# A change to a kernel

A Trainium2 kernel in raw Bass. Each change is traced through the code before it is run; then its result is given, and at the end why.

## The inputs

From the reference program:

~~~python
kernel_name = 'mk_flamingo_gated_d1_seqx_r4_7e499d'
~~~

The reference program's inputs, by name, type and shape:

~~~text
x: float32 [16, 128, 512]
ctx_2048: float32 [16, 128, 512]
g_xattn: float32 [1]
g_ffn: float32 [1]
L0_xattn_gamma: float32 []
L0_ffn_down_w: float32 [512, 256]
L0_ffn_down_b: float32 [256]
L0_ffn_up_w: float32 [256, 512]
L0_ffn_up_b: float32 [512]
L0_ffn_router_w: float32 [512, 8]
L0_ffn_router_b: float32 [8]
L0_ffn_shared_w1: float32 [256, 256]
L0_ffn_shared_b1: float32 [256]
L0_ffn_shared_w2: float32 [256, 256]
L0_ffn_shared_b2: float32 [256]
L0_ffn_core_w: float32 [512, 512]
L0_ffn_core_b: float32 [512]
L0_ffn_e0_w1: float32 [256, 256]
L0_ffn_e0_b1: float32 [256]
L0_ffn_e0_w2: float32 [256, 256]
L0_ffn_e0_b2: float32 [256]
L0_ffn_e1_w1: float32 [256, 512]
L0_ffn_e1_b1: float32 [512]
L0_ffn_e1_w2: float32 [512, 256]
L0_ffn_e1_b2: float32 [256]
L0_ffn_e2_w1: float32 [256, 768]
L0_ffn_e2_b1: float32 [768]
L0_ffn_e2_w2: float32 [768, 256]
L0_ffn_e2_b2: float32 [256]
L0_ffn_e3_w1: float32 [256, 1024]
L0_ffn_e3_b1: float32 [1024]
L0_ffn_e3_w2: float32 [1024, 256]
L0_ffn_e3_b2: float32 [256]
L0_ffn_e4_w1: float32 [256, 256]
L0_ffn_e4_b1: float32 [256]
L0_ffn_e4_w2: float32 [256, 256]
L0_ffn_e4_b2: float32 [256]
L0_ffn_e5_w1: float32 [256, 512]
L0_ffn_e5_b1: float32 [512]
L0_ffn_e5_w2: float32 [512, 256]
L0_ffn_e5_b2: float32 [256]
L0_ffn_e6_w1: float32 [256, 768]
L0_ffn_e6_b1: float32 [768]
L0_ffn_e6_w2: float32 [768, 256]
L0_ffn_e6_b2: float32 [256]
L0_ffn_e7_w1: float32 [256, 1024]
L0_ffn_e7_b1: float32 [1024]
L0_ffn_e7_w2: float32 [1024, 256]
L0_ffn_e7_b2: float32 [256]
~~~

## The kernel

This version passes the check below. Parts that the changes do not touch are left out, as marked.

~~~python
from contextlib import ExitStack
import numpy as np
import concourse.bass as bass
from concourse import mybir
F32 = mybir.dt.float32
F16 = mybir.dt.float16
U32 = mybir.dt.uint32
I32 = mybir.dt.int32
ALU = mybir.AluOpType
ACT = mybir.ActivationFunctionType
AX = mybir.AxisListType
P = 128
B, D, L = 16, 128, 512
NH, DH = 8, 16
QUADS = NH // 2
LB = L // P
# ... lines 17 to 19 left out
E = len(HID)
LAT = 256
# ... lines 22 to 24 left out
FIRST = [sum(TILES[:e]) for e in range(E + 1)]
# ... lines 26 to 29 left out
C_CORE = C_DOWN + LB * LAT
C_UP = C_CORE + LB * L
NCOL = C_UP + 2 * L
WCH = NCOL // B
# ... lines 34 to 37 left out
K_ID, K_M1, K_M2, K_ME, K_MO, K_PH, K_IOTA, K_COST, K_E = 0, 128, 256, 384, 385, 386, 388, 396, 428
NCONST = 460
G4 = 4
NG = B // G4
BLK = 256
ROWS = B * D
REGION = ROWS + BLK
DUMP = E * REGION
# ... lines 46 to 54 stand in the diff
    def __init__(self, sem, step=1):
        self.sem, self.step, self.value, self.at = sem, step, 0, {}
    def plan(self, *key, n=1):
        self.value += self.step * n
        self.at[key] = self.value
class Clock:
# ... lines 61 to 63 left out
    def wait(self, tally, *key, apart=False):
        if key not in tally.at:
            assert self.turn is None and key[0] < 0
            return
        v = tally.at[key]
        if self.turn is not None:
            later = (key[0] + self.period,) + key[1:]
            v = v + self.turn * (tally.at[later] - v)
            if apart or self.apart:
                v = self.eng.to_reg(v)
                self.eng.wait_ge(self.setup.sem, self.setup.value)
        self.eng.wait_ge(tally.sem, v)
# ... lines 76 to 96 left out
def half_columns(b1):
    cols = []
    for e in range(E):
        for s in range(HALVES[e]):
            both = np.zeros((P, 8), np.float32)
            n = min(4, TILES[e] - 4 * s)
            both[:, :n] = b1[e][:, 4 * s:4 * s + n]
            both[:, 4:4 + n] = 1
            cols.append(both)
    return cols
def constants():
# ... lines 108 to 116 stand in the diff
    c[:, K_IOTA:K_IOTA + E] = np.arange(E)
# ... lines 118 to 125 stand in the diff
    d[:, K2_ID:K2_ID + B] = 2 * (P * np.arange(B) + np.arange(P)[:, None])
    d[:, K2_DUMP:K2_DUMP + 2] = 2 * (ROWS + P * np.arange(2) + np.arange(P)[:, None])
    packed = [e + 8 * (HALVES[e] - 1) + 16 * HBASE[e] + 256 * FIRST[e] for e in range(E)]
    d[:, K2_PACK:K2_PACK + E] = np.diff([0] + packed)
    return c
def program(nc, x, ctx_kv, gx, gf, gamma, wall, bcol, b2, rw, rb, upb, coreb, const, ones, out):
    x1s = nc.dram_tensor("x1_rows", [B, P, L], F32, kind="Internal").ap()
    us = nc.dram_tensor("u_rows", [B, P, L], F32, kind="Internal").ap()
    sq = nc.dram_tensor("q_scratch", [B, P, PARTS, L], F16, kind="Internal").ap()
    sk = nc.dram_tensor("k_scratch", [B, P, PARTS, L], F16, kind="Internal").ap()
    sd = nc.dram_tensor("den_scratch", [B, 2, NH, L], F32, kind="Internal").ap()
    with ExitStack() as whole:
        ps = lambda n, s, c: c.enter_context(nc.psum_tensor(n, s, F32))
        sb = lambda n, s, d=F32, c=whole: c.enter_context(nc.sbuf_tensor(n, s, d))
        sem = lambda n: whole.enter_context(nc.semaphore(n))
# ... lines 141 to 143 left out
            "X": sb("X", [P, G4, L]), "XA": sb("XA", [P, G4, L]), "u": sb("u", [P, G4, L]),
# ... lines 145 to 164 left out
def attention(nc, c, keep, sb, ps, sem, x, ctx_kv, gx, gf, gamma, wall, const, ones, x1s, us, sq, sk, sd):
    cst, whi, wlo, gate = keep["cst"], keep["whi"], keep["wlo"], keep["gate"]
    ident = cst[:, K_ID:K_ID + P]
    A = lambda n, s, d=F32: sb(n, s, d, c)
    X, XA, u = keep["X"], keep["XA"], keep["u"]
# ... lines 170 to 175 left out
        own = [A(f"{n}{i}", [P, 2, QUADS // 2, L], F16) for n in ("QS", "KS")]
# ... lines 177 to 182 left out
    QS, KS, VT = zip(*pair)
# ... lines 184 to 199 left out
    T = lambda n, step=1: Tally(sem(n), step)
# ... lines 201 to 209 left out
    t_max, t_dve, t_pool = T("dve_max"), T("dve_small"), T("pool")
    t_cst.plan("all")
    STEPS, BEHIND = 8, 7
    def pe_jobs(w):
        jobs = []
        for s in range(STEPS):
            t, n = divmod(STEPS * w + s - BEHIND, STEPS)
            before, m = divmod(STEPS * w + s - BEHIND - 1, STEPS)
# ... lines 218 to 306 left out
    def sync(sp, tail):
        def stack(ck, b, g, side):
            scr, dst, stored = ((sq, QS[b % 2], t_sq), (sk, KS[b % 2], t_sk))[side]
            ck.wait(stored, b)
            ck.wait(t_ring, b - 2, "st", 4 * g + 3, 3)
            for a in range(2):
                src = scr[ck.index(b)].rearrange("(n a g d) r q -> g a (d r) n q", a=2, g=2, d=DH)[g, a]
# ... lines 314 to 328 left out
        def body(ck, w):
# ... lines 330 to 359 left out
            if b < B:
                for side in ((0, 1) if w < 0 else (1, 0)):
                    scr, hl, high, t_, last = ((sq, qhl, 0, t_sq, "ql"), (sk, khl, 1, t_sk, "kl"))[side]
# ... lines 363 to 401 left out
        over_windows(sp, body, tail, apart=True)
    def tensor(pe, tail):
# ... lines 404 to 408 left out
        def body(ck, w):
            if w < 0:
                return
            for kind, b, *rest in pe_jobs(w):
# ... lines 413 to 423 left out
                elif kind == "st":
                    s, j = rest
                    g, lb = s // 4, s % 4
# ... lines 427 to 435 left out
                elif kind == "pv":
                    s, half = rest
                    g, lb = s // 4, s % 4
# ... lines 439 to 457 left out
                else:
# ... lines 459 to 463 left out
                    for n in range(2):
                        lb = 2 * a + n
# ... lines 466 to 468 left out
    def scalar(act, tail):
# ... lines 470 to 481 left out
        def body(ck, w):
            if w < 0:
                return
            row = sums = None
            for kind, b, *rest in pe_jobs(w):
# ... lines 487 to 489 left out
                if kind == "pv":
                    s, half = rest
                    if s % 4 == 3 and half == 1:
                        sums = b, s
                    continue
                key = (b, kind, *rest)
                bank = ring[place[key] % 3]
                ck.wait(t_ring, *key)
                if kind == "st":
# ... lines 499 to 502 left out
                    if row:
                        max_row(ck, *row)
                        row = None
                    if sums:
                        value_sums(ck, *sums)
                        sums = None
                elif kind == "m":
# ... lines 510 to 512 left out
                    row = b, g
                    if w == 0:
                        max_row(ck, *row)
                        row = None
                else:
                    a, = rest
                    src = bank[:, 0:2 * P].rearrange("p (l j g d) -> p l g j d", l=2, g=2, d=DH)
# ... lines 520 to 568 left out
    def gpsimd(pool, tail):
# ... lines 570 to 572 left out
        def job(ck, b, what):
# ... lines 574 to 640 left out
            elif what == "wlo":
                ck.wait(t_pool, b, "whi")
                cols = bass.ds(ck.index(b) * WCH, WCH)
# ... lines 644 to 688 left out
    def scores_read(eng):
        eng.wait_ge(t_max.sem, t_max.value)
# ... lines 691 to 693 left out
def ffn(nc, c, keep, sb, ps, sem, ends, x1s, us, bcol, b2, rw, rb, upb, coreb, const, out):
    cst, whi, wlo, gate = keep["cst"], keep["whi"], keep["wlo"], keep["gate"]
    ident = cst[:, K_ID:K_ID + P]
    A = lambda n, s, d=F32: sb(n, s, d, c)
    X, XA, u = keep["X"], keep["XA"], keep["u"]
# ... lines 699 to 702 left out
    uh, ul = A("uh", [P, LB, L], F16), A("ul", [P, LB, L], F16)
    bc, b2s, rws, rbb, tb, lp, gb, zs, Z = (keep[n] for n in ("bc", "b2s", "rws", "rbb", "tb", "lp", "gb", "zs", "Z"))
    uf = A("uf", [P, LB, L])
    gbs = u[:, :, :].rearrange("p t q -> p (t q)").bitcast(F16)
    gbh, gbl = (gbs[:, k * NT * 32:(k + 1) * NT * 32].rearrange("p (n c) -> p n c", c=32) for k in range(2))
# ... lines 708 to 721 stand in the diff
    bcur = A("bcur", [P, 2, 8])
    meta = [A(f"meta{i}", [P, 2, META]) for i in range(4)]
    gcur, to = A("gcur", [P, 4, 2]), A("to", [P, 2, 2], U32)
    tmp = [v[:, :, :].rearrange("p k q -> p (k q)") for v in (uh, ul)]
    wide_, wide2 = (v.bitcast(F32)[:, 0:NJ * E].rearrange("p (j e) -> p j e", e=E) for v in tmp)
    tr = tmp[0].bitcast(F32)[:, NJ * E:NJ * (E + 3)].rearrange("p (n j) -> p n j", n=3)
    ti = tmp[1].bitcast(I32)[:, NJ * E:NJ * (E + 6)].rearrange("p (n j) -> p n j", n=6)
    sah_of = lambda r, i: sah[i] if i or r else lp[:, :].bitcast(F16)[:, 0:L]
    row_of = lambda r, i: rows[i] if i < 2 or r else firsts[i - 2]
    sah = [b2s[:, :].bitcast(F16), A("sah1", [P, L], F16)[:, :]]
    sal = [A(f"sal{i}", [P, L], F16)[:, :] for i in range(2)]
    rows = [A(f"rows{i}", [P, ROW // 2])[:, :].bitcast(F16) for i in range(2)]
    guh, gul = A("guh", [P, LB, L], F16), A("gul", [P, LB, L], F16)
    XB = A("XB", [P, G4, L])
    ysb = [A(f"ysb{i}", [P, 2, LAT]) for i in range(2)]
    acc = A("acc", [P, B, LAT])
# ... lines 738 to 740 left out
    sa = [y[:, :, :].rearrange("p a c -> p (a c)") for y in ysb]
# ... lines 742 to 753 left out
    Y = [ps(f"Y{i}", [P, G4, LAT], c) for i in range(2)]
    EH = [ps(f"EH{i}", [P, 2, L], c) for i in range(2)]
    H = [EH[i // 2][:, i % 2, :] for i in range(4)]
    N = [Y[i // 2][:, 2 * (i % 2):2 * (i % 2) + 2, :].rearrange("p t q -> p (t q)") for i in range(4)]
    RT = [Y[1][:, 2 * i:2 * i + 2, :].rearrange("p t q -> p (t q)").bitcast(F16) for i in range(2)]
    EY = [Y[1][:, 2 * i:2 * i + 2, :] for i in range(2)]
    T = lambda n, step=1: Tally(sem(n), step)
# ... lines 761 to 765 left out
    t_pe, t_act, t_dve, t_pool = T("f_pe"), T("f_act"), T("f_dve"), T("f_pool")
    t_sc = [T(f"scatter_out{i}", 16) for i in range(G4)]
    t_zr = T("zero_rows", 16)
# ... lines 769 to 775 left out
    R_ = lambda names: [("r", n) for n in names]
    route_a = [f"max{t}" for t in range(G4)] + [f"idx{t}" for t in range(G4)] + ["ef", "m1", "m2", "ms", "cs", "ca"]
    route_p = ["psum", "prcp", "q2", "p2s", "dz"]
    route_b = ["rk", "p1", "p2", "sl", "su"]
    route_c = ["e1", "g1", "g2", "G1", "G2", "Gi", "G"]
    tables = ["nf", "nz", "ni", "nb", "H", "c1", "c2", "c3", "ex", "dx", "A", "M1", "r1", "M2", "r2", "pki", "D", "valid",
              "e", "h", "t", "f", "b", "sub", "ro0", "ro1", "ro2", "ro", "wo0", "wo", "bo0", "bo"]
    four = lambda name: [(name, k) for k in range(4)]
    def seq(engine, r):
        cur = lambda ops: [(r, *o) for o in ops if r < NG]
# ... lines 786 to 822 stand in the diff
    for name, tally in ENGINES:
        for o in [o for r in BODIES for o in seq(name, r)]:
            if o[1] != "sc":
                tally.plan(*o)
    for r in range(NG):
# ... lines 828 to 846 left out
    bank = lambda *o: N[early[o]] if o in early else H[place[o] % 4]
# ... lines 848 to 898 left out
    t_z, t_zd, t_zp = T("f_z"), T("f_zd"), T("f_zp")
    def wait(eng, tally, *key):
        tally, key = moved.get((tally, key), (tally, key))
        if key in tally.at:
            eng.wait_ge(tally.sem, tally.at[key])
        else:
            assert key[0] in (-1, NG) or key[0] == "C" and key[1] < 0, key
    def sync(sp):
# ... lines 907 to 937 left out
        def rest():
# ... lines 939 to 943 left out
            def sums(r):
                wait(sp, t_act, r, "acc", 1)
                sp.dma_start(by_token[:, G4 * r:G4 * r + G4, 0, :], acc[:, G4 * r:G4 * r + G4, :]).then_inc(t_as.sem, 16)
            blocks = lambda d: d.rearrange("(a p) c -> p a c", p=P)
            def fillers():
                wait(sp, t_dve, NG - 1, "r", "nz")
                for e in range(E):
                    v = sp.value_load(nz[0:1, e:e + 1], min_val=e * REGION, max_val=e * REGION + ROWS)
                    sp.dma_start(blocks(gsc[bass.ds(v, BLK), :]), blank).then_inc(t_zr.sem, 16)
            for r in range(NG - 1):
                if r >= 1:
                    load_x(r + 1)
                if r == NG - 2:
                    sp.wait_ge(t_zd.sem, 11)
                    sp.dma_start(blocks(gsc[DUMP:DUMP + BLK, :]), blank).then_inc(t_zr.sem, 16)
                if r == 1:
                    sp.wait_ge(t_zd.sem, 9)
# ... lines 961 to 963 left out
                for t in range(G4):
                    if r == 0 and t == 1:
                        load_x(1)
                    if r == NG - 2 and t == 1:
# ... lines 968 to 981 stand in the diff
                if j >= 4:
                    sp.wait_ge(t_gc.sem, t_gc.at[j - 4,])
                    sp.wait_ge(t_to.sem, t_to.at[j - 4,])
# ... lines 985 to 990 stand in the diff
            wait(sp, t_pe, NG - 1, "a", 1)
            xloads = C_ORDER[4:12]
            for j in range(NJ - 3):
                load(j + 3)
# ... lines 995 to 999 left out
            for s in range(2):
                sp.wait_ge(t_ad[s].sem, t_ad[s].value)
# ... lines 1002 to 1015 left out
    def tensor(pe):
        def three(dst, wc, mh, ml, first, last, swap=False, skip=False):
            for n, (a, b) in enumerate(((whi, mh), (wlo, mh), (whi, ml))):
                l, r = (b, a[:, wc]) if swap else (a[:, wc], b)
                m = pe.matmul(dst, l, r, start=first and n == 0, stop=last and n == 2, skip_group_check=skip)
            return m
# ... lines 1022 to 1031 left out
        def read_out(q, name, i):
            if True:
                if name == "lt":
                    wait(pe, t_dve, q, "r", "lred")
                elif name == "core":
                    wait(pe, t_dve, q, "core", i)
                elif name in ("rk", "tot"):
# ... lines 1039 to 1044 stand in the diff
            if (r, name, i) in place:
                bank_free((r, name, i))
                dst = bank(r, name, i)
            elif (r, name, i) in early:
                dst = bank(r, name, i)
                if name != "uT":
                    wait(pe, t_act, 0, "uT", early[0, name, i])
# ... lines 1052 to 1056 left out
            elif name == "lg":
                for k in range(LB):
                    wait(pe, t_act, r, "uT", k)
                    m = pe.matmul(dst[32 * k:32 * k + 32, :], rws[:, k, :], uf[:, k, :], start=True, stop=True)
            elif name == "lt":
                wait(pe, t_act, r, "lg", 0)
                for t in range(G4):
                    m = pe.transpose(dst[:, t * P:t * P + P], lp[:, t * P:t * P + P], ident)
            elif name == "h":
                for k in range(LB):
                    if i == 0:
                        wait(pe, t_act, r, "uh", k)
# ... lines 1069 to 1074 stand in the diff
                        wait(pe, t_pool, r, "gh", k)
                        wait(pe, t_dve, r, "gl", k)
                for k in range(2):
                    c0 = C_W1 + (FIRST[E] + i) * LAT + k * P
                    m = three(dst, slice(c0, c0 + P), gh[:, k, :], gl[:, k, :], k == 0, k == 1)
            elif name == "rt":
                for k in range(2 if i == 0 else 0):
                    wait(pe, t_pool, r, "gh", k)
                    wait(pe, t_dve, r, "gl", k)
                if i >= 2:
                    wait(pe, t_act, r, "row", i - 2)
                elif r >= 1:
                    wait(pe, t_act, r - 1, "row", i + 2)
                for n, g_ in enumerate((gh, gl)):
                    for k in range(2):
                        c0 = (2 * n + k) * P
                        m = pe.transpose(RT[i % 2][:, c0:c0 + P], g_[:, k, i * P:i * P + P], ident16)
            elif name == "rk":
                wait(pe, t_dve, r, "r", "ms")
# ... lines 1094 to 1098 left out
                m = pe.matmul(dst[:, 0:G4 * E].rearrange("p (t e) -> p t e", e=E), everyone,
                              carry[:, r, :].unsqueeze(1).broadcast_to([P, G4, E]), start=False, stop=True, skip_group_check=True)
            elif name == "tot":
                wait(pe, t_dve, r, "r", "ca")
                m = pe.matmul(dst[:, 0:E], everyone, carry[:, NG, :], start=True, stop=True)
# ... lines 1104 to 1117 stand in the diff
                    dst = Y[0][:, t, :]
                    c0 = C_W2 + (FIRST[E] + i) * LAT
# ... lines 1120 to 1126 stand in the diff
        def core(r, i, dst):
            for k in range(LB):
                if i == 0:
                    wait(pe, t_act, r, "guh", k)
                    wait(pe, t_dve, r, "gul", k)
                c0, cols = C_CORE + k * L, slice(i * P, i * P + P)
                m = three(dst, slice(c0, c0 + L), guh[:, k, cols], gul[:, k, cols], k == 0, k == LB - 1, swap=True)
            return m
        def hidden(j, v):
            wait(pe, t_gt[j % 4], j)
            g = gT[j % 4]
            for n in range(2):
                if j >= 2:
                    wait(pe, t_act, "E", j - 2, n)
# ... lines 1141 to 1143 left out
                for s in range(2):
                    tile = 2 * n + s
                    dst = EH[j % 2][:, n, s * BLK:(s + 1) * BLK]
# ... lines 1147 to 1150 left out
        def output(j, v):
# ... lines 1152 to 1156 left out
            for n in range(2):
                wait(pe, t_ah, "E", j, n)
                wait(pe, t_dve, "E", j, n)
                for s in range(2):
                    tile = 2 * n + s
                    wc = bass.ds(v + (C_W2 + tile * LAT), LAT)
                    for a in range(2):
                        cols = slice(a * P, a * P + P)
# ... lines 1165 to 1172 left out
        def logits_0():
            pe.wait_ge(t_in.sem, t_in.value)
            do(0, "lg", 0)
        def rest():
            ends["products"](pe)
            do(0, "h", 1)
            pe.wait_ge(t_z.sem, 3)
            bias_products(0, NT).then_inc(t_z.sem, 1)
            for o in seq("pe", 0):
                if o in early:
                    continue
# ... lines 1184 to 1190 stand in the diff
                    pe.matmul(Y[0][:, 2, :], cst[:, K_M2:K_M2 + P], b2s[:, :], start=False, stop=True).then_inc(t_z.sem, 1)
# ... lines 1192 to 1198 stand in the diff
                if j < NJ:
                    at[j] = pe.value_load(wo[0:1, j:j + 1], min_val=0, max_val=(NT - 4) * LAT)
                    hidden(j, at[j])
                if j >= 1:
                    output(j - 1, at[j - 1])
            for n in range(2):
                wait(pe, t_act, "E", NJ - 1, n)
                wait(pe, t_act, "E", NJ - 2, n)
            for i in range(G4):
                core(NG - 1, i, H[i]).then_inc(t_pe.sem, 1)
            for kind, n in C_STEPS:
                if kind == TURN:
                    wait(pe, sum_of(n), "C", n, "sum")
# ... lines 1212 to 1216 left out
                else:
# ... lines 1218 to 1221 left out
                    for k in range(2):
                        c0 = C_UP + k * L
# ... lines 1224 to 1228 left out
    def scalar(act):
        def do(r, name, i):
            if (r, name, i) in place or (r, name, i) in early:
                src = bank(r, name, i)
# ... lines 1233 to 1252 left out
            elif name == "gu":
                wait(act, t_dve, r, "ul", i)
                wait(act, t_pe, r, "lg", 0)
                wait(act, t_act, r, "uT", i)
                m = act.activation(uf[:, i, :], uf[:, i, :], ACT.Gelu)
            elif name == "guh":
                wait(act, t_act, r, "gu", i)
                wait(act, t_pe, r - 1, "core", G4 - 1)
                m = act.copy(guh[:, i, :], uf[:, i, :])
            elif name == "row":
                wait(act, t_pe, r, "rt", i)
                wait(act, t_sc[i], r - 1, i)
# ... lines 1265 to 1267 left out
            elif name == "pexp":
                wait(act, t_dve, r, "r", "lcl")
                m = act.activation(pe_[:, :, :], lg[:, :, :], ACT.Exp)
            elif name == "e2":
                wait(act, t_dve, r, "r", "dz")
                m = act.activation(red[:, 4, :], red[:, 3, :], ACT.Exp)
            elif name == "sah":
                wait(act, t_act, r, "a", i)
                wait(act, t_pe, r - 1, "y", i)
                if r == 1 and i == 0:
# ... lines 1278 to 1285 stand in the diff
                    wait(act, t_sc[2], r, 2)
                    wait(act, t_sc[3], r, 3)
                if r == 0 and i == 1:
                    ends["merged"](act)
                m = act.copy(acc[:, G4 * r + 2 * i:G4 * r + 2 * i + 2, :], Y[0][:, 2 * i:2 * i + 2, :])
            m.then_inc(t_act.sem, 1)
        def columns(j):
            v = act.value_load(bo[0:1, j:j + 1], min_val=0, max_val=8 * (sum(HALVES) - 1))
            if j >= 2:
                wait(act, t_act, "E", j - 2, 1)
            act.copy(bcur[:, j % 2, :], tabs[:, bass.ds(v, 8)]).then_inc(t_bc.sem, 1)
        def gates(j):
# ... lines 1298 to 1301 left out
            act.copy(gcur[:, j % 4, :].unsqueeze(2), meta[j % 4][:, :, bass.ds(v, 1)]).then_inc(t_gc.sem, 1)
        def rest():
            do(0, "e2", 0)
            ends["products"](act)
            for r in BODIES:
                for o in seq("act", r):
                    if r == 0 and o[1] in ("pexp", "e2"):
                        continue
                    if o == (0, "a", 0):
                        ends["sums"](act)
                    do(*o)
# ... lines 1313 to 1321 stand in the diff
            columns(0)
            for j in range(NJ):
                for n in range(2):
                    wait(act, t_pe, "E", j, "h", n)
# ... lines 1326 to 1333 left out
                    m.then_inc(t_act.sem, 1)
                    if j >= 2:
                        wait(act, t_pe, "E", j - 2, "y")
                    wait(act, t_act, "E", j, n)
                    act.copy(ah[j % 2][:, 2 * n:2 * n + 2, :], af[j % 2][:, 2 * n:2 * n + 2, :]).then_inc(t_ah.sem, 1)
# ... lines 1339 to 1342 left out
            for n in range(B):
                wait(act, t_pe, "C", n, TURN)
                wait(act, t_pe, "C", n - 8, FIN)
                act.copy(piece(oh, n), token(n)).then_inc(t_act.sem, 1)
        def biases():
            act.wait_ge(t_in.sem, t_in.value)
            act.activation(gb[:, :], bc[:, 0:NT], ACT.Gelu).then_inc(t_z.sem, 1)
        def exponents_0():
            ends["early"](act)
            do(0, "pexp", 1)
        return {"biases": biases, (B, "sums"): exponents_0}, rest
    def vector(dve):
        wide = lambda v: v.unsqueeze(2).broadcast_to([P, G4, E])
        R = lambda n: red[:, n, :]
# ... lines 1357 to 1362 stand in the diff
            if what == "lred":
                wait(dve, t_pe, r, "lt", 0)
                src = bank(r, "lt", 0).rearrange("p (t k c) -> p t c k", t=G4, k=LB)
                return dve.tensor_reduce(lg[:, :, :], src[:, :, 0:E, :], AX.X, ALU.add)
            if what == "lb":
# ... lines 1368 to 1378 left out
            if what[:3] == "max":
                own("lcl")
                t = int(what[3:])
                return dve.max(t8[:, t, :], lg[:, t, :])
            if what[:3] == "idx":
                own("max" + what[3:])
                t = int(what[3:])
# ... lines 1386 to 1392 stand in the diff
            if what == "prcp":
                own("psum")
                return dve.reciprocal(R(2), R(1))
            if what == "q2":
                return dve.tensor_tensor(pp[:, :, :], pe_[:, :, :], m2[:, :, :], ALU.mult)
            if what == "p2s":
                own("q2")
                return dve.tensor_reduce(R(5), pp[:, :, :], AX.X, ALU.add)
            if what == "dz":
                own("p2s")
                return dve.scalar_tensor_tensor(out=R(3), in0=R(5), scalar=-1.0, in1=R(2), op0=ALU.add, op1=ALU.mult)
# ... lines 1404 to 1410 stand in the diff
                return dve.tensor_tensor(ms[:, :, :], m1[:, :, :], m2[:, :, :], ALU.add)
            if what == "cs":
                own("ms")
                return dve.tensor_reduce(csum[:, :], ms[:, :, :].rearrange("p t e -> p e t"), AX.X, ALU.add)
            if what == "ca":
                own("cs")
                return dve.tensor_tensor(carry[:, r + 1, :], carry[:, r, :], csum[:, :], ALU.add)
            if what == "rk":
                wait(dve, t_pe, r, "rk", 0)
                return dve.tensor_tensor(rk[:, :, :], bank(r, "rk", 0)[:, 0:G4 * E].rearrange("p (t e) -> p t e", e=E),
# ... lines 1421 to 1447 stand in the diff
                return dve.tensor_copy(Gp[:, :, META - 1], cs2[:, K2_ID + G4 * r:K2_ID + G4 * r + G4])
            if what == "G":
# ... lines 1450 to 1456 stand in the diff
            if what == "nz":
                own("nf")
                return dve.tensor_tensor(nz[:, :], nf[:, :], k2(K2_BASE), ALU.add)
            if what == "ni":
# ... lines 1461 to 1551 left out
        def do(r, name, i):
            if name == "uf":
                wait(dve, t_pe, 0, "uT", i)
                m = dve.tensor_copy(uf[:, i, :], bank(0, "uT", i))
            elif name == "lpc":
                dve.wait_ge(t_zp.sem, 1)
                wait(dve, t_pe, 0, "lg", 0)
                m = dve.tensor_copy(lp[:, :], bank(0, "lg", 0))
            elif name == "ul":
                wait(dve, t_act, r, "uT", i)
                wait(dve, t_act, r, "uh", i)
                wait(dve, t_pe, r - 1, "h", 1)
                m = dve.tensor_tensor(ul[:, i, :], uf[:, i, :], uh[:, i, :], ALU.subtract)
            elif name == "gl":
                wait(dve, t_act, r, "h", i)
                wait(dve, t_pool, r, "gh", i)
                m = dve.tensor_tensor(gl[:, i, :], gf_[:, i, :], gh[:, i, :], ALU.subtract)
            elif name == "gul":
                wait(dve, t_act, r, "guh", i)
                m = dve.tensor_tensor(gul[:, i, :], uf[:, i, :], guh[:, i, :], ALU.subtract)
            elif name == "sal":
# ... lines 1573 to 1578 stand in the diff
                wait(dve, t_dve, r, "r", "G")
                wait(dve, t_dve, r, "r", "Gi")
                wait(dve, t_sc[i], r - 1, i)
                m = dve.tensor_copy(row_of(r, i).bitcast(F32)[:, LAT:LAT + META], Gp[:, i, 0:META])
            elif name == "core":
                wait(dve, t_pe, r, "core", i)
                wait(dve, t_xx[r % 2], r)
                src = bank(r, "core", i) if (r, "core", i) in place else H[i]
                m = dve.scalar_tensor_tensor(out=xb[r][:, i, :], in0=src, scalar=gate[:, 4:5],
                                             in1=xb[r][:, i, :], op0=ALU.mult, op1=ALU.add)
            elif name == "r":
                m = route(r, i)
            m.then_inc(t_dve.sem, 1)
        def constant_terms():
            dve.wait_ge(t_z.sem, 1)
# ... lines 1594 to 1596 left out
            m.then_inc(t_z.sem, 1)
            dve.wait_ge(t_z.sem, 2)
# ... lines 1599 to 1601 left out
            m.then_inc(t_z.sem, 1)
        ops_0 = seq("dve", 0)
        upto = lambda o: ops_0.index(o) + 1
        def set_up():
# ... lines 1606 to 1608 left out
                do(*o)
            dve.memset(gbh[:, :, :], 0.0).then_inc(t_zd.sem, 1)
            dve.memset(gbl[:, :, :], 0.0).then_inc(t_zd.sem, 1)
            dve.wait_ge(t_in.sem, t_in.value)
            dve.tensor_tensor(rbb[:, :, :], rbb[:, :, :], cst[:, K_COST:K_COST + G4 * E].rearrange("p (t e) -> p t e", t=G4),
# ... lines 1614 to 1620 stand in the diff
            do(0, "lpc", 0)
        def select_0():
            for o in ops_0[LB + 1:upto((0, "r", "dz"))]:
                do(*o)
# ... lines 1625 to 1627 left out
                do(*o)
        def rest():
            ends["products"](dve)
            dve.memset(hc[:, :, :], 0.0).then_inc(t_zd.sem, 1)
            dve.wait_ge(t_zd.sem, 8)
# ... lines 1633 to 1639 stand in the diff
                    dve.memset(blank, 0.0).then_inc(t_zd.sem, 1)
# ... lines 1641 to 1649 stand in the diff
                        wait(dve, t_ah, "E", j, n)
                        if j >= 2:
                            wait(dve, t_pe, "E", j - 2, "y")
                        dve.tensor_tensor(al[j % 2][:, 2 * n:2 * n + 2, :], af[j % 2][:, 2 * n:2 * n + 2, :],
                                          ah[j % 2][:, 2 * n:2 * n + 2, :], ALU.subtract).then_inc(t_dve.sem, 1)
# ... lines 1655 to 1660 left out
            def token_sum(n):
                wait(dve, t_al[n % 8], "C", n)
                dve.tensor_tensor(*summands(n), ALU.add).then_inc(t_sum.sem, 1)
            token_sum(0)
            for kind, n in C_STEPS:
                if kind == TURN:
                    if n + 1 < G4:
                        token_sum(n + 1)
                    wait(dve, t_act, "C", n, "oh")
                    dve.tensor_tensor(piece(ol, n), token(n), piece(oh, n), ALU.subtract).then_inc(t_dve.sem, 1)
# ... lines 1671 to 1673 left out
                dst = XB[:, t - 12, :] if t >= 12 else where[t][0]
# ... lines 1675 to 1688 left out
    def gpsimd(pool):
        cast = lambda dst, src, by=1.0: pool.tensor_scalar(dst, src, by, 1.0, ALU.mult, ALU.mult)
        def do(r, name, i):
            if name == "sc":
                wait(pool, t_dve, r, "meta", i)
                wait(pool, t_act, r, "row", i)
                wait(pool, t_dve, r, "r", "su")
                for k in range(2):
                    pool.indirect_dma_start(out=gsc[:, :], out_offset=bass.IndirectOffsetOnAxis(ap=slots[:, r, k, i:i + 1], axis=0),
                                            in_=row_of(r, i).bitcast(F32), in_offset=None).then_inc(t_sc[i].sem, 16)
                return
            if name == "uhp":
                wait(pool, t_dve, 0, "uf", i)
                m = cast(uh[:, i, :], uf[:, i, :])
            elif name == "gh":
                wait(pool, t_act, r, "h", i)
                wait(pool, t_pe, r - 1, "rt", G4 - 1)
                m = cast(gh[:, i, :], gf_[:, i, :])
            m.then_inc(t_pool.sem, 1)
# ... lines 1708 to 1724 left out
        def rest():
# ... lines 1726 to 1731 left out
            def add(j):
# ... lines 1733 to 1768 left out
~~~

## The check

Each version is built for the chip and then run in the instruction-level simulator with its race detector on. The run must end, and the outputs must be finite and agree with the reference within bounds. A version can fail by a data race, a semaphore race, a deadlock, NaN or inf, wrong values, a read of memory that it has not written, or a refusal by the build. The simulator fills memory that was never written with NaN and refuses most reads of bytes that still belong to an earlier tile. The race detector takes semaphore waits and drains, with what follows from them, as order. Queue order serves between TensorE's matmuls and transposes, except in the row-tile case below; on another engine it does not order a compute instruction's write after an earlier compute instruction's read, whatever the distance. It also counts as data races, when nothing orders them, two engines on one PSUM bank and 32-partition quadrant, reads included; two matmuls from different row tiles of one tiling mode into one bank and quadrant; and two Pool instructions in which different Q7 cores both read or both write the same 16 partitions, the cores being counted from each operand's start partition. A wait on an engine's compute instruction covers its earlier compute instructions. Most reads of SBUF or PSUM bytes last written under another tensor's name are refused, padding included.

## Change 1, to the kernel above

~~~diff
--- before.py
+++ after.py
@@ -46,9 +46,10 @@
 HALVES = [1 if t <= 4 else 2 for t in TILES[:E]]
 HBASE = [sum(HALVES[:e]) for e in range(E)]
 NJ = (2 * ROWS // BLK + E - 1) * 2 - HALVES.count(1)
-K2_LT, K2_ONE, K2_J, K2_H, K2_BASE, K2_PACK = 0, 128, 256, 320, 328, 336
-K2_ID, K2_DUMP = 344, 360
-NCONST2 = 362
+K2_LT, K2_ONE, K2_J, K2_H, K2_BASE, K2_PACK = 0, 64, 128, 192, 200, 208
+K2_ID, K2_DUMP = 216, 232
+NCONST2 = 234
+STACK = 3
 META = 16
 ROW = 2 * LAT + 2 * META
 class Tally:
@@ -108,9 +109,11 @@
     c = np.zeros((P, NCONST + NCONST2), np.float32)
     c[:, K_ID:K_ID + P] = np.eye(P)
     for q in range(4):
-        c[32 * q:32 * q + E, K_M1:K_M1 + E] = 1 - np.eye(E)
-    c[0:E, K_M2:K_M2 + E] = 1
-    c[E, K_M2 + E] = 0.1
+        for k in range(STACK):
+            c[32 * q:32 * q + E, K_M1 + 32 * k:K_M1 + 32 * k + E] = 1 - np.eye(E)
+    for k in range(STACK):
+        c[0:E, K_M2 + 32 * k:K_M2 + 32 * k + E] = 1
+        c[E, K_M2 + 32 * k + E] = 0.1
     even = (np.arange(P) % 32) < DH
     c[:, K_ME], c[:, K_MO] = even, ~even
     c[:, K_PH] = -0.5
@@ -118,8 +121,9 @@
     c[:, K_COST:K_COST + 4 * E] = np.tile(np.float32(COST_LAMBDA) * np.array([2 * LAT * h for h in HID], np.float32), 4)
     c[:, K_E:K_E + 4 * E] = np.e
     d = c[:, NCONST:]
-    d[:, K2_LT:K2_LT + P] = np.arange(P)[:, None] < np.arange(P)[None, :]
-    d[:, K2_ONE:K2_ONE + P] = 1
+    low = np.arange(P)[:, None] < np.arange(P)[None, :]
+    d[:, K2_LT:K2_LT + P // 2] = low.astype(np.float16).view(np.float32)
+    d[:, K2_ONE:K2_ONE + P // 2] = np.ones((P, P), np.float16).view(np.float32)
     d[:, K2_J:K2_J + NJ] = np.arange(NJ)
     d[:, K2_H:K2_H + E] = HALVES
     d[:, K2_BASE:K2_BASE + E] = REGION * np.arange(E)
@@ -708,14 +712,15 @@
     gf_, gh, gl = A("gf", [P, 2, L]), A("gh", [P, 2, L], F16), A("gl", [P, 2, L], F16)
     lg, pe_, pp, t8, t8i = A("lg", [P, G4, E]), A("pexp", [P, G4, E]), A("pp", [P, G4, E]), A("top", [P, G4, 8]), A("topi", [P, G4, 8], U32)
     red = A("red", [P, 8, G4])
-    ef, m1, m2 = A("ef", [P, NG, 2, G4]), A("m1", [P, G4, E]), A("m2", [P, G4, E])
-    Gp, ident16 = A("Gp", [P, G4, 32]), A("id16", [P, P], F16)[:, :]
-    ms, csum, carry = A("msum", [P, G4, E]), A("csum", [P, E]), A("carry", [P, NG + 1, E])
-    Ga, Gb = A("Ga", [P, G4, E]), A("Gb", [P, G4, E])
-    cs2, tabs, GT = A("cst2", [P, NCONST2]), A("tabs", [P, 8 * sum(HALVES)]), A("GT", [32, L])
-    lower, everyone = cs2[:, K2_LT:K2_LT + P], cs2[:, K2_ONE:K2_ONE + P]
-    rk, pk, slf = A("rk", [P, G4, E]), A("pk", [P, 2, G4, E]), A("slf", [P, NG, 2, G4])
-    slots, gat = A("slots", [P, NG, 2, G4], U32), A("gat", [P, NG, 2, G4])
+    ef, m1, m2 = A("ef", [P, 2, G4]), A("m1", [P, G4, E]), A("m2", [P, G4, E])
+    Gp, ident16 = A("Gp", [P, G4, 32 * STACK]), A("id16", [P, P], F16)[:, :]
+    ms, csum, carry = A("msum", [P, G4, E], F16), A("csum", [P, E]), A("carry", [P, NG + 1, E], F16)
+    cs2, tabs, GT = A("cst2", [P, NCONST2]), A("tabs", [P, 8 * sum(HALVES)]), [A(f"GT{i}", [32 * STACK, L], F16) for i in range(2)]
+    Zs = Z[:, :].bitcast(F16)[0:32 * STACK, 0:LAT]
+    lower, everyone = (cs2[:, n:n + P // 2].bitcast(F16) for n in (K2_LT, K2_ONE))
+    rk, pk, slf = A("rk", [P, G4, E]), A("pk", [P, 2, G4, E]), A("slf", [P, 2, G4])
+    Ga, Gb = pk[:, 0], pk[:, 1]
+    slots, gat = A("slots", [P, NG, 2, G4], U32), A("gat", [P, 2, G4])
     nf, nz, ni, nb = A("nf", [P, E]), A("nz", [P, E], I32), A("ni", [P, E], I32), A("nb", [P, E], I32)
     hc = A("hc", [P, 4, 16])
     ro, wo, bo, eo = (A(n, [P, NJ], I32) for n in ("ro", "wo", "bo", "eo"))
@@ -786,37 +791,34 @@
         old = lambda ops: [(r - 1, *o) for o in ops if r > 0]
         if r == 0:
             return [(0, *o) for o in {
-                "pe": four("uT") + [("lg", 0), ("lt", 0), ("h", 0), ("h", 1), ("rk", 0)] + four("rt") + [("a", 0), ("a", 1), ("gt", 0)],
-                "act": [("pexp", 1), ("e2", 0), ("h", 0), ("h", 1)] + four("gu") + four("guh") + four("row") +
-                       [("a", 0), ("sah", 0), ("a", 1), ("sah", 1), ("gt", 0)],
+                "pe": four("uT") + [("lg", 0), ("lt", 0), ("h", 0), ("h", 1), ("rk", 0)] + four("rt") + [("gt", 0)],
+                "act": [("pexp", 1), ("e2", 0), ("h", 0), ("h", 1)] + four("gu") + four("guh") + four("row") + [("gt", 0)],
                 "dve": four("uf") + [("lpc", 0)] + four("ul") + R_(["lred", "lb", "lmx", "lsub", "lcl"] + route_a + route_p) +
-                       [("gl", 0), ("gl", 1)] + R_(route_c) + four("meta") + R_(route_b) + four("gul") + [("sal", 0), ("sal", 1)],
+                       [("gl", 0), ("gl", 1)] + R_(route_c) + four("meta") + R_(route_b) + four("gul") + [("gtl", 0)],
                 "pool": four("uhp") + [("gh", 0), ("gh", 1)] + four("sc"),
             }[engine]]
         last = r == NG - 1
-        shared = cur([("a", 0), ("a", 1)])
+        older = lambda ops: [(r - 2, *o) for o in ops if r > 1]
         if engine == "pe":
-            ahead = cur(four("uT")) + old([("y", 0), ("core", 0)]) + cur([("lg", 0), ("h", 0), ("lt", 0), ("h", 1), ("rk", 0)]) + \
-                (cur([("tot", 0)]) if last else []) + old([("core", 1)]) + cur(four("rt")) + old([("core", 2)])
+            ahead = cur(four("uT")) + older([("y", 1)]) + old([("a", 0), ("a", 1)]) + \
+                cur([("lg", 0), ("lt", 0), ("h", 0), ("h", 1), ("rk", 0)] + ([("tot", 0)] if last else [])) + \
+                old([("y", 0), ("core", 0)]) + cur(four("rt") + [("gt", 0)]) + old([("core", 1), ("core", 2)])
             if last:
-                return ahead + shared + old([("y", 1), ("core", 3)]) + cur([("gt", 0), ("y", 0), ("y", 1)])
-            return ahead + old([("core", 3), ("y", 1)]) + shared + cur([("gt", 0)])
+                return ahead + old([("y", 1)]) + cur([("a", 0), ("a", 1)]) + old([("core", 3)]) + cur([("y", 0), ("y", 1)])
+            return ahead + old([("core", 3)])
         if engine == "act":
-            ahead = cur([(n, k) for k in range(LB) for n in ("uT", "uh")] + [("lg", 0), ("h", 0), ("h", 1), ("pexp", 1), ("e2", 0)]) + \
-                cur(four("row") + four("gu"))
-            shared = cur([("a", 0), ("sah", 0), ("a", 1), ("sah", 1)])
-            before = old([("acc", 0), ("acc", 1)])
+            ahead = cur([(n, k) for k in range(LB) for n in ("uT", "uh")]) + old([("a", 0), ("sah", 0)]) + cur([("lg", 0)]) + \
+                old([("a", 1), ("sah", 1)]) + older([("acc", 0), ("acc", 1)]) + cur([("h", 0), ("h", 1), ("pexp", 1), ("e2", 0)]) + \
+                cur(four("row") + [("gt", 0)] + four("gu"))
             if last:
-                return ahead + shared + before + cur([("gt", 0)] + four("guh") + [("acc", 0), ("acc", 1)])
-            return ahead + cur(four("guh")) + before + shared + cur([("gt", 0)])
+                return ahead + old([("acc", 0), ("acc", 1)]) + cur([("a", 0), ("sah", 0), ("a", 1), ("sah", 1)] + four("guh") + [("acc", 0), ("acc", 1)])
+            return ahead + cur(four("guh"))
         if engine == "dve":
-            ahead = cur(four("ul")) + old([("core", 0)]) + cur(R_(["lred", "lb", "lmx", "lsub", "lcl"] + route_a) + [("gl", 0)]) + \
-                cur(R_(route_b) + [("gl", 1)]) + (cur(R_(tables[:2])) if last else []) + cur(R_(route_p + route_c) + four("meta")) + \
-                old([("core", 1)]) + (cur(R_(tables[2:])) if last else []) + old([("core", 2)])
-            low = cur([("sal", 0), ("sal", 1)])
-            if last:
-                return ahead + low + old([("core", 3)]) + cur(four("gul"))
-            return ahead + old([("core", 3)]) + cur(four("gul")) + low
+            ahead = cur(four("ul")) + old([("sal", 0)]) + cur(R_(["lred", "lb", "lmx", "lsub", "lcl"] + route_a) + [("gl", 0)]) + \
+                old([("sal", 1)]) + cur(R_(route_b) + [("gl", 1)]) + (cur(R_(tables[:2])) if last else []) + \
+                cur(R_(route_p + route_c) + four("meta")) + old([("core", 0)]) + cur([("gtl", 0)]) + old([("core", 1)]) + \
+                (cur(R_(tables[2:])) if last else []) + old([("core", 2)])
+            return ahead + (cur([("sal", 0), ("sal", 1)]) if last else []) + old([("core", 3)]) + cur(four("gul"))
         return cur([("gh", 0), ("gh", 1)] + four("sc"))
     ENGINES = (("pe", t_pe), ("act", t_act), ("dve", t_dve), ("pool", t_pool))
     BODIES = range(NG)
@@ -968,14 +970,18 @@
                         fillers()
                     wait(sp, t_dve, r, "core", t)
                     sp.dma_start(xbs[r * G4 + t], xb[r][:, t, :]).then_inc(t_xs.sem, 16)
-                sums(r)
+                if r < NG - 2:
+                    sums(r)
             wait(sp, t_dve, NG - 1, "r", "ro")
-            for i in range(G4):
-                sp.wait_ge(t_sc[i].sem, t_sc[i].value)
-            sp.wait_ge(t_zr.sem, 16 * (E + 1))
             wait(sp, t_pe, NG - 1, "uT", LB - 1)
+            def all_rows_out():
+                for i in range(G4):
+                    sp.wait_ge(t_sc[i].sem, t_sc[i].value)
+                sp.wait_ge(t_zr.sem, 16 * (E + 1))
             def load(j):
                 at = sp.value_load(ro[0:1, j:j + 1], min_val=0, max_val=DUMP)
+                if j == 0:
+                    all_rows_out()
                 if j >= 4:
                     wait(sp, t_pe, "E", j - 4, "h", 1)
                 sp.dma_start_transpose(gT[j % 4], gsc[bass.ds(at, BLK), 0:LAT].bitcast(F16)).then_inc(t_gt[j % 4].sem, 16)
@@ -985,6 +991,7 @@
                 sp.dma_start(meta[j % 4][:, :, :], blocks(gsc[bass.ds(at, BLK), LAT:LAT + META])).then_inc(t_mt[j % 4].sem, 16)
             for j in range(3):
                 load(j)
+            sums(NG - 2)
             sums(NG - 1)
             sp.wait_ge(t_xs.sem, t_xs.value)
             wait(sp, t_dve, NG - 1, "gul", LB - 1)
@@ -1039,6 +1046,8 @@
                     wait(pe, t_dve, q, "r", "rk" if name == "rk" else "nf")
                 elif name == "uT":
                     wait(pe, t_act, q, "uh", i)
+                elif name == "gt":
+                    wait(pe, t_dve, q, "gtl", 0)
                 else:
                     wait(pe, t_act, q, name, i)
         def do(r, name, i):
@@ -1069,6 +1078,8 @@
                         wait(pe, t_dve, r, "ul", k)
                     c0 = C_DOWN + k * LAT + i * P
                     m = three(dst, slice(c0, c0 + P), uh[:, k, :], ul[:, k, :], k == 0, k == LB - 1)
+                    if r and i == 0 and k == 1:
+                        do(r, "lt", 0)
             elif name == "a":
                 if i == 0:
                     for k in range(2):
@@ -1104,14 +1115,14 @@
             elif name == "gt":
                 wait(pe, t_dve, r, "r", "G")
                 for t in range(G4):
-                    m = pe.transpose(dst[0:32, t * P:t * P + P], Gp[:, t, :], ident)
+                    m = pe.transpose(dst[0:32 * STACK, t * P:t * P + P], Gp[:, t, :], ident)
             elif name == "y":
                 if i == 0:
                     if r == 0:
-                        pe.wait_ge(t_z.sem, 7)
+                        pe.wait_ge(t_z.sem, 8)
                     wait(pe, t_act, r - 1, "acc", 1)
                 else:
-                    wait(pe, t_act, r, "gt", 0)
+                    wait(pe, t_dve, r, "gtl", 0)
                 wait(pe, t_pool, r, "sah", i)
                 wait(pe, t_dve, r, "sal", i)
                 for t in range(G4):
@@ -1120,7 +1131,7 @@
                     cols = slice(t * P, t * P + P)
                     m = three(dst, slice(c0, c0 + LAT), sah_of(r, i)[:, cols], sal[i][:, cols], i == 0 and t % 2 == 0, False, swap=True, skip=True)
                     if i == 1:
-                        m = pe.matmul(dst, GT[:, t * P:t * P + P], Z[0:32, :], start=False, stop=True, skip_group_check=True)
+                        m = pe.matmul(dst, GT[r % 2][:, t * P:t * P + P], Zs, start=False, stop=True, skip_group_check=True)
             elif name == "core":
                 m = core(r, i, dst)
             m.then_inc(t_pe.sem, 1)
@@ -1184,7 +1195,7 @@
                 if o[1] == "rk":
                     pe.wait_ge(t_in2.sem, t_in2.value)
                     pe.wait_ge(t_zd.sem, 6)
-                if o[1:] == ("a", 1):
+                if o[1:] == ("gt", 0):
                     pe.wait_ge(t_z.sem, 5)
                     wait(pe, t_dve, 0, "r", "lred")
                     pe.matmul(Y[0][:, 2, :], cst[:, K_M1:K_M1 + P], zs[:, :], start=True, stop=False)
@@ -1192,7 +1203,8 @@
                 do(*o)
             for r in BODIES[1:]:
                 for o in seq("pe", r):
-                    do(*o)
+                    if o[1] != "lt":
+                        do(*o)
             wait(pe, t_dve, NG - 1, "r", "wo")
             at = {}
             for j in range(NJ + 1):
@@ -1278,8 +1290,9 @@
                     act.wait_ge(t_z.sem, 6)
                 m = act.mul(sah_of(r, i), sa[i], 0.1)
             elif name == "gt":
-                wait(act, t_pe, r - 1, "y", 1)
-                m = act.copy(GT[:, :], src[0:32, :])
+                if r >= 2:
+                    wait(act, t_pe, r - 2, "y", 1)
+                m = act.copy(GT[r % 2][:, :], src[0:32 * STACK, :])
             elif name == "acc":
                 wait(act, t_pe, r, "y", 1)
                 if r == NG - 1 and i == 0:
@@ -1313,9 +1326,9 @@
                     if o == (0, "guh", 3):
                         act.wait_ge(t_z.sem, 4)
                         act.copy(zs[:, :], Y[0][:, 0, :]).then_inc(t_z.sem, 1)
-                    elif o == (0, "a", 1):
+                    elif o == (0, "row", 3):
                         act.wait_ge(t_z.sem, 6)
-                        act.copy(Z[:, :], Y[0][:, 2, :]).then_inc(t_z.sem, 1)
+                        act.copy(Zs, Y[0][0:32 * STACK, 2, :]).then_inc(t_z.sem, 1)
             wait(act, t_dve, NG - 1, "r", "bo")
             act.wait_ge(t_in2.sem, t_in2.value)
             act.wait_ge(t_xs.sem, t_xs.value)
@@ -1357,6 +1370,7 @@
         iota = cst[:, K_IOTA:K_IOTA + E].unsqueeze(1).broadcast_to([P, G4, E])
         per_j = lambda v: v.unsqueeze(1).broadcast_to([P, NJ, E])
         jota = cs2[:, K2_J:K2_J + NJ]
+        copies = Gp[:, :, :].rearrange("p t (k c) -> p t k c", k=STACK)
         k2 = lambda n: cs2[:, n:n + E]
         def route(r, what):
             own = lambda n: wait(dve, t_dve, r, "r", n)
@@ -1386,7 +1400,7 @@
                 return dve.max_index(t8i[:, t, :], t8[:, t, :], lg[:, t, :])
             if what == "ef":
                 own("idx3")
-                return dve.tensor_copy(ef[:, r, :, :], t8i[:, :, 0:2].rearrange("p t n -> p n t"))
+                return dve.tensor_copy(ef[:, :, :], t8i[:, :, 0:2].rearrange("p t n -> p n t"))
             if what == "psum":
                 wait(dve, t_pool, r, "pexp", 1)
                 return dve.tensor_reduce(R(1), pe_[:, :, :], AX.X, ALU.add)
@@ -1404,7 +1418,7 @@
             if what in ("m1", "m2"):
                 own("ef")
                 n = int(what[1]) - 1
-                return dve.tensor_tensor((m1, m2)[n][:, :, :], iota, wide(ef[:, r, n, :]), ALU.is_equal)
+                return dve.tensor_tensor((m1, m2)[n][:, :, :], iota, wide(ef[:, n, :]), ALU.is_equal)
             if what == "ms":
                 own("m2")
                 wait(dve, t_pe, r - 1, "rk", 0)
@@ -1421,27 +1435,31 @@
                                          k2(K2_BASE).unsqueeze(1).broadcast_to([P, G4, E]), ALU.add)
             if what in ("p1", "p2"):
                 own("rk")
+                if r == 0:
+                    own("G")
                 n = int(what[1]) - 1
                 return dve.tensor_tensor(pk[:, n, :, :], rk[:, :, :], (m1, m2)[n][:, :, :], ALU.mult)
             if what == "sl":
                 own("p2")
-                return dve.tensor_reduce(slf[:, r, :, :], pk[:, :, :, :], AX.X, ALU.add)
+                return dve.tensor_reduce(slf[:, :, :], pk[:, :, :, :], AX.X, ALU.add)
             if what == "su":
                 own("sl")
-                return dve.tensor_copy(slots[:, r, :, :], slf[:, r, :, :])
+                return dve.tensor_copy(slots[:, r, :, :], slf[:, :, :])
             if what == "e1":
                 wait(dve, t_pool, r, "e2", 0)
                 return dve.tensor_scalar(R(5), R(4), 1.0, None, ALU.add)
             if what == "g1":
                 own("e1")
-                return dve.reciprocal(gat[:, r, 0, :], R(5))
+                return dve.reciprocal(gat[:, 0, :], R(5))
             if what == "g2":
                 own("g1")
-                return dve.tensor_tensor(gat[:, r, 1, :], R(4), gat[:, r, 0, :], ALU.mult)
+                return dve.tensor_tensor(gat[:, 1, :], R(4), gat[:, 0, :], ALU.mult)
             if what in ("G1", "G2"):
                 n = int(what[1]) - 1
                 own("g2")
-                return dve.tensor_tensor((Ga, Gb)[n][:, :, :], (m1, m2)[n][:, :, :], wide(gat[:, r, n, :]), ALU.mult)
+                if r:
+                    own("sl")
+                return dve.tensor_tensor((Ga, Gb)[n], (m1, m2)[n][:, :, :], wide(gat[:, n, :]), ALU.mult)
             if what == "Gi":
                 wait(dve, t_pe, r - 1, "gt", 0)
                 wait(dve, t_dve, r - 1, "meta", G4 - 1)
@@ -1450,7 +1468,8 @@
                 own("G2")
                 wait(dve, t_pe, r - 1, "gt", 0)
                 wait(dve, t_dve, r - 1, "meta", G4 - 1)
-                return dve.tensor_tensor(Gp[:, :, 0:E], Ga[:, :, :], Gb[:, :, :], ALU.add)
+                ga, gb_ = (v.unsqueeze(2).broadcast_to([P, G4, STACK, E]) for v in (Ga, Gb))
+                return dve.tensor_tensor(copies[:, :, :, 0:E], ga, gb_, ALU.add)
             if what == "nf":
                 wait(dve, t_pe, r, "tot", 0)
                 return dve.tensor_copy(nf[:, :], bank(r, "tot", 0)[:, 0:E])
@@ -1573,6 +1592,10 @@
                 wait(dve, t_pool, r, "sah", i)
                 m = dve.scalar_tensor_tensor(out=sal[i], in0=sa[i], scalar=0.1, in1=sah_of(r, i),
                                              op0=ALU.mult, op1=ALU.subtract)
+            elif name == "gtl":
+                wait(dve, t_act, r, "gt", 0)
+                low = GT[r % 2][32:64, :]
+                m = dve.tensor_tensor(low, bank(r, "gt", 0)[32:64, :], low, ALU.subtract)
             elif name == "meta":
                 if r == 1 and i == 2:
                     ends["last"](dve)
@@ -1614,7 +1637,7 @@
                               ALU.subtract).then_inc(t_zd.sem, 1)
             dve.memset(Gp[:, :, :], 0.0).then_inc(t_zd.sem, 1)
             dve.wait_ge(t_zd.sem, 4)
-            dve.memset(Gp[:, :, E:E + 1], 1.0).then_inc(t_zd.sem, 1)
+            dve.memset(copies[:, :, :, E:E + 1], 1.0).then_inc(t_zd.sem, 1)
             dve.tensor_copy(ident16, ident).then_inc(t_zd.sem, 1)
             dve.memset(carry[:, 0, :], 0.0).then_inc(t_zd.sem, 1)
             dve.wait_ge(t_zd.sem, 7)
@@ -1633,7 +1656,6 @@
             dve.wait_ge(t_in2.sem, t_in2.value)
             for r in BODIES:
                 if r == 1:
-                    dve.wait_ge(t_z.sem, 7)
                     dve.memset(zrow, 0.0).then_inc(t_zd.sem, 1)
                 if r == NG - 1:
                     wait(dve, t_pe, 2, "uT", LB - 1)
@@ -1641,9 +1663,12 @@
                     dve.wait_ge(t_zd.sem, 10)
                     dve.tensor_copy(blank[:, :, LAT + META - 1], cs2[:, K2_DUMP:K2_DUMP + 2]).then_inc(t_zd.sem, 1)
                 for o in (ops_0[upto((0, "gl", 1)):] if r == 0 else seq("dve", r)):
-                    if o == (0, "sal", 0):
+                    do(*o)
+                    if o == (1, "ul", LB - 1):
                         ends["late"]["vector"]()
-                    do(*o)
+                    if o == (0, "gtl", 0):
+                        dve.wait_ge(t_z.sem, 7)
+                        dve.tensor_tensor(Zs[64:96, :], Y[0][64:96, 2, :], Zs[64:96, :], ALU.subtract).then_inc(t_z.sem, 1)
             for j in range(NJ + 1):
                 if j < NJ:
                     for n in range(2):
~~~

### Trace

1. Hunks in order.
   - The K2 offsets shrink, and STACK=3 is new.
   - K_M1 and K_M2 get three copies at columns 32k.
   - `lower` and `everyone` become fp16 packed in f32 words.
   - In SBUF, `ef`, `slf` and `gat` lose their r axis. `Gp` becomes [P,4,96]. `ms` and `carry` become F16. `GT` becomes two F16 [96,512]. `Zs` is an F16 view of `Z`. `Ga`/`Gb` alias `pk`.
   - `seq` changes. For r=0, `a`/`sah`/`sal` leave and `gtl` arrives. For r>=1, `a`, `sah`, `sal`, `y` and `acc` of older blocks run later.
   - The sync queue moves `sums(NG-2)` and the scatter waits.
   - `read_out` of `gt` waits on `gtl`. `lt` is issued inside `h` 0.
   - `y` waits for t_z 8 and for `gtl`, and uses `GT[r % 2]` and `Zs`.
   - ACT writes `GT` rows 0:96 and `Zs`. DVE adds `gtl` and the Zs subtraction.

2. Constants. K2_LT is 0..63, K2_ONE 64..127, K2_J 128..191, then H 192, BASE 200, PACK 208, ID 216..231 and DUMP 232..233, for a total of 234. K_E is 428 and NCONST 460, so E=8. ROWS/BLK=8, so NJ is at most (16+7)*2=46, under 64. 128 fp16 values fill 64 f32 words. The layout closes.

3. Do the stacked products give the right sum? `GT` rows 0..31 are high, rows 32..63 become `bank - low` (the residual), and rows 64..95 are high. `Zs` rows 0..63 are high, and rows 64..95 become the residual. The sum is hh+lh+hl. Row 15 holds token ids, even and at most 4094, exact in fp16, against a zero Z row. K_M1 copies reach column 32*2+8. This closes.

4. Space: `Gp` adds 1024 bytes. cs2 saves 512, Ga/Gb 256, ef/slf/gat 96 each, ms 64 and carry 80. The two GTs take 2*1024, as before. The net is smaller.

5. Ga/Gb on `pk`.
   - r=0: G reads pk, then p1 writes it, behind `own("G")`.
   - r>=1: p1(r) waits `own("rk")`, a later DVE tick than G(r-1), so it covers that read. G1(r) waits `own("sl")`.
   - ef(r) sits behind idx3(r), g1(r) behind e1(r), and sl(r) behind p2(r). Each covers the previous block's readers. This closes.
   - `carry` holds counts per partition of at most 16 per expert, exact in fp16.

6. t_z. The values are 4 bias products, 5 zs copy (after guh 3), 6 PE (before gt 0), 7 ACT Zs (after row 3), 8 DVE. PE's rt(0,2..3) needs row(0,0..1), which follows guh, so there is no cycle. DVE reads `Y[0][64:96, 2, :]` only after 7, when ACT's read has finished, and `y` writes Y[0] only after 8. This closes.

7. GT banks. `gtl` waits for ACT `gt`, and `read_out` waits for `gtl`. `GT[r % 2]` is rewritten after `wait(act, t_pe, r - 2, "y", 1)`, and y(r-2,1) had waited for gtl(r-2). This closes.

8. Block r=1 by hand from `seq`.
   - PE: uT(1)x4, a(0,0), a(0,1), lg(1), h(1,0) with lt(1) inside, h(1,1), rk(1), y(0,0), core(0,0), rt(1), gt(1), and so on.
   - ACT: uT/uh(1), a(0,0), sah(0,0), lg(1), a(0,1), sah(0,1), h(1).
   - DVE: ul(1)x4, sal(0,0), lred(1), and so on.
   - Before the change, PE ran y(0,0) directly after uT(1) and ahead of lg(1), and sah(0,0) and sal(0,0) belonged to block 0.

9. Which buffer carries sah(0,0)? The unchanged line says `sah_of = lambda r, i: sah[i] if i or r else lp[:, :].bitcast(F16)[:, 0:L]`. For r=0, i=0 it is the first 1024 bytes of each row of `lp`. Is `lp` free from sah(0,0) to y(0,0)? `lt` reads `lp[:, t * P:t * P + P]` after `wait(pe, t_act, r, "lg", 0)`. For r=1 the logits must therefore be put into `lp` by ACT lg(1), and all 512 columns are used. The body of ACT `lg` is left out, but the `lt` lines fix its destination.

10. ACT now runs sah(0,0), which writes the lp bytes, then lg(1), which overwrites them. Two readers remain.
    - DVE sal(0,0): `in1=sah_of(r, i)` with r=0, i=0.
    - PE y(0,0): `sah_of(r, i)[:, cols]` as the stationary operand.

11. Does anything hold lg(1) back until sal(0,0) has read? ACT lg(1) depends on PE lg(1). That depends on `wait(pe, t_act, r, "uT", k)` and on its bank. Counting the placed outputs of block 1 as uT 0..3, a 4..5, lg 6, the bank was last uT(1,2), whose reader is ACT's `uh`. sal(0,0) on DVE follows ul(1) and waits for sah(0,0), which ACT issues immediately before lg(1). No printed line puts sal(0,0) before lg(1). Formerly the cover was y(0,0), which waits for sal(0,0) and preceded PE lg(1). That cover has moved behind rk(1). The read and the write are unordered.

12. y(0,0) on its own: lt(1) waits for ACT lg(1), and y(0,0) is issued after lt(1). It always finds fp32 logits read as fp16 halves, so token block 0 is also wrong on every schedule. If the left-out ACT `lg` lines did wait for y(0,0), PE lt(1) would be stuck behind lg(1) while y(0,0) sat behind lt(1), a hang. The former order needed no such wait, because ACT's wait on PE lg(1) covered y(0,0).

13. Remaining places. sah(1,0) uses b2s after t_z 6. sah(1,1) waits y(0,1), early in PE block 2. gh(r) waits for ACT h(r), hence PE h(r), which follows a(r-1). In the last block a(3,1) reuses the bank of gt(3), freed by gtl(3), and y(2,1) precedes acc(2), a(3) and sah(3). No cycle shows. The tick of lt precedes that of h 0 in plan and in issue, and m of h ends at k=3.

14. Weighing. The fault is the lifetime of the `lp` alias: sah(0,0) is still needed by sal(0,0) and y(0,0) when lg(1) writes `lp`. The unordered pair, ACT's write against DVE's read, comes before the wrong product of y(0,0) can reach an output, and the detector is on. The forecast is a data race on `lp`, with wrong values behind it and a hang only if an unseen wait exists.

Verdict before the run: it fails with a data race (chance of passing: 5 in 100).

### Result

The version produced NaN or inf.

~~~text
NonfiniteError: lp has 257 nan elements, 0.39215087890625%
~~~

## Trying a fix

Steps 9 to 12 found it. 257 of 65536 is 0.39215 percent, and `lp` as [128, 512] fp16 has 65536 values; fp32 logits read that way fit NaN, so the reader was likely `sal` (0, 0). By then `b2s` is free to hold this block.

~~~diff
--- before.py
+++ after.py
@@ -732,5 +732,5 @@
     tr = tmp[0].bitcast(F32)[:, NJ * E:NJ * (E + 3)].rearrange("p (n j) -> p n j", n=3)
     ti = tmp[1].bitcast(I32)[:, NJ * E:NJ * (E + 6)].rearrange("p (n j) -> p n j", n=6)
-    sah_of = lambda r, i: sah[i] if i or r else lp[:, :].bitcast(F16)[:, 0:L]
+    sah_of = lambda r, i: sah[i]
     row_of = lambda r, i: rows[i] if i < 2 or r else firsts[i - 2]
     sah = [b2s[:, :].bitcast(F16), A("sah1", [P, L], F16)[:, :]]
@@ -1287,5 +1287,5 @@
                 wait(act, t_act, r, "a", i)
                 wait(act, t_pe, r - 1, "y", i)
-                if r == 1 and i == 0:
+                if r == 0 and i == 0:
                     act.wait_ge(t_z.sem, 6)
                 m = act.mul(sah_of(r, i), sa[i], 0.1)
~~~

`lp` then no longer holds `sah` (0, 0). `sah` (0, 0) writes `b2s` after t_z 6, which PE raises on its last printed read of `b2s`, and ACT reaches it without a cycle. `sah` (1, 0) rewrites `b2s` only behind `y` (0, 0), which had waited for `sal` (0, 0). No space is added. The remaining risk is a left-out reader or wait, or a second fault in the reordered blocks that the NaN hid. Chance of passing: 80 in 100.

The patched version passed the check.

The pass bears out that block 0's high half can live in `b2s`; the patched version was not run on a chip. The patch cures the fault and gives up no printed overlap or part of the change. Its second edit was not tested alone: ACT already waits for t_z 6 after `row` 3 of block 0, ahead of `sah` (0, 0), so it likely adds no order. No other printed alias needs mending.

## Why change 1 failed

Deciding rule, from the code: a borrowed buffer must be read out before its owner refills it. The body of ACT's lg is left out; that lg(1) refills `lp` is inferred from the `lt` lines. Before the change, PE issued y(0,0), which waits for sal(0,0), ahead of lg(1), and ACT's lg(1) waits for PE's. A chip would be harmed too: lt(1) waits for lg(1), and y(0,0) is issued later, so it takes logits as operands.

The trace in hindsight. Steps 9 to 12 found the fault, but step 14 ranked its effects wrongly. Step 12 said y(0,0) "always finds fp32 logits read as fp16 halves", and then treated this only as "also wrong", as if the result stayed finite. About one fp32 low half in 32 has all five fp16 exponent bits set, and nearly all of those are NaN. Over thousands of words some NaN among the operands was to be expected. Step 14 put the race first because "the detector is on", without asking whether a NaN would stop the run earlier.

The pair in step 11 does lack a printed order, but the message reports no race. The hang was named only for the case of an unseen wait, and the result gives it no support.

To carry over. When a reordering moves work on a buffer borrowed through a bitcast past its owner's next write, the overlap is a fault. If fp32 data is then read as fp16, expect NaN from the low halves, not merely wrong finite values.
